# Per-parity DMA completion semaphores for the max rows and output stores, and a new order for the TensorE prologue around the first Q/K projection and the output-bias matmuls

A Trainium2 kernel in raw Bass, reviewed for correctness before it was run.

## The reference

~~~python
import numpy as np
import jax
import jax.numpy as jnp
def _softmax(x, axis=-1):
    return jax.nn.softmax(x, axis=axis)
def _gelu(x):
    return jax.nn.gelu(x, approximate=True)
def _silu(x):
    return jax.nn.silu(x)
def _sigmoid(x):
    return jax.nn.sigmoid(x)
def _layernorm(x, axis=-1, eps=1e-05):
    m = jnp.mean(x, axis=axis, keepdims=True)
    v = jnp.var(x, axis=axis, keepdims=True)
    return (x - m) / jnp.sqrt(v + eps)
def _scatter_add(tgt, idx, src, axis=0):
    return tgt.at[idx].add(src)
def _segment_sum(src, seg, n):
    return jax.ops.segment_sum(src, seg, n)
kernel_name = 'mk_conv_seq_d1_conv_nhwc128_r2_e515cf'
def setup_inputs(seed: int=0):
    np.random.seed(seed)
    _w = jnp.asarray
    def _rec_inputs():
        import jax
        import jax.numpy as jnp
        _gk = jax.random.key(seed)
        x = -0.0002928 + 1 * jax.random.normal(jax.random.fold_in(_gk, 1), (8, 32, 32, 64), jnp.float32)
        return x
    x = _rec_inputs()
    def _L0_conv_setup():
        import jax, jax.numpy as jnp
        import numpy as np
        GROUPS = 8
        EPS = 1e-05
        def group_norm(x, gamma, beta):
            B, H, W, C = x.shape
            g = GROUPS
            xg = x.reshape(B, H, W, g, C // g)
            mean = jnp.mean(xg, axis=(1, 2, 4), keepdims=True)
            var = jnp.var(xg, axis=(1, 2, 4), keepdims=True)
            xg = (xg - mean) / jnp.sqrt(var + EPS)
            return gamma * xg.reshape(B, H, W, C) + beta
        key = jax.random.key(seed)
        ks = jax.random.split(key, 6)
        B, H, W, C = (8, 32, 32, 64)
        s = 1.0 / np.sqrt(C)
        return {'x': jax.random.normal(ks[0], (B, H, W, C), jnp.float32), 'gamma': jnp.ones((C,), jnp.float32), 'beta': jnp.zeros((C,), jnp.float32), 'wq': jax.random.normal(ks[1], (C, C), jnp.float32) * s, 'bq': jnp.zeros((C,), jnp.float32), 'wk': jax.random.normal(ks[2], (C, C), jnp.float32) * s, 'bk': jnp.zeros((C,), jnp.float32), 'wv': jax.random.normal(ks[3], (C, C), jnp.float32) * s, 'bv': jnp.zeros((C,), jnp.float32), 'wp': jax.random.normal(ks[4], (C, C), jnp.float32) * s, 'bp': jnp.zeros((C,), jnp.float32)}
    _L0_conv_all = _L0_conv_setup()
    _L0_conv_in = {k: v for k, v in _L0_conv_all.items() if k in ('gamma', 'beta', 'wq', 'bq', 'wk', 'bk', 'wv', 'bv', 'wp', 'bp')}
    del _L0_conv_all
    return {'x': x, 'L0_conv_gamma': _L0_conv_in['gamma'], 'L0_conv_beta': _L0_conv_in['beta'], 'L0_conv_wq': _L0_conv_in['wq'], 'L0_conv_bq': _L0_conv_in['bq'], 'L0_conv_wk': _L0_conv_in['wk'], 'L0_conv_bk': _L0_conv_in['bk'], 'L0_conv_wv': _L0_conv_in['wv'], 'L0_conv_bv': _L0_conv_in['bv'], 'L0_conv_wp': _L0_conv_in['wp'], 'L0_conv_bp': _L0_conv_in['bp']}
def reference(x, L0_conv_gamma, L0_conv_beta, L0_conv_wq, L0_conv_bq, L0_conv_wk, L0_conv_bk, L0_conv_wv, L0_conv_bv, L0_conv_wp, L0_conv_bp):
    import jax
    import jax.numpy as jnp
    def _L0_conv_ref(x, gamma, beta, wq, bq, wk, bk, wv, bv, wp, bp):
        import jax, jax.numpy as jnp
        import numpy as np
        GROUPS = 8
        EPS = 1e-05
        def group_norm(x, gamma, beta):
            B, H, W, C = x.shape
            g = GROUPS
            xg = x.reshape(B, H, W, g, C // g)
            mean = jnp.mean(xg, axis=(1, 2, 4), keepdims=True)
            var = jnp.var(xg, axis=(1, 2, 4), keepdims=True)
            xg = (xg - mean) / jnp.sqrt(var + EPS)
            return gamma * xg.reshape(B, H, W, C) + beta
        B, H, W, C = x.shape
        scale = jnp.asarray(C, jnp.float32) ** (-0.5)
        xn = group_norm(x, gamma, beta)
        N = H * W
        xf = xn.reshape(B, N, C)
        q = xf @ wq + bq
        k = xf @ wk + bk
        v = xf @ wv + bv
        attn = jnp.einsum('bnc,bmc->bnm', q, k) * scale
        attn = jax.nn.softmax(attn, axis=-1)
        out = jnp.einsum('bnm,bmc->bnc', attn, v)
        out = out @ wp + bp
        return (xf + out).reshape(B, H, W, C)
    def _gn(v, G=32, eps=1e-05):
        B_, H_, W_, C_ = v.shape
        g = v.reshape(B_, H_, W_, G, C_ // G)
        m = jnp.mean(g, axis=(1, 2, 4), keepdims=True)
        s = jnp.var(g, axis=(1, 2, 4), keepdims=True)
        return ((g - m) / jnp.sqrt(s + eps)).reshape(v.shape)
    def _ln_c(v, eps=1e-06):
        m = jnp.mean(v, axis=-1, keepdims=True)
        s = jnp.var(v, axis=-1, keepdims=True)
        return (v - m) / jnp.sqrt(s + eps)
    def _ln_t(v, eps=1e-05):
        m = jnp.mean(v, axis=-1, keepdims=True)
        s = jnp.var(v, axis=-1, keepdims=True)
        return (v - m) / jnp.sqrt(s + eps)
    def _to_tokens(v):
        B_, H_, W_, C_ = v.shape
        return v.reshape(B_, H_ * W_, C_)
    def _from_tokens(t, like):
        return t.reshape(like.shape)
    x = _L0_conv_ref(x, L0_conv_gamma, L0_conv_beta, L0_conv_wq, L0_conv_bq, L0_conv_wk, L0_conv_bk, L0_conv_wv, L0_conv_bv, L0_conv_wp, L0_conv_bp)
    return x
_drawn_inputs = setup_inputs
def setup_inputs(seed=0):
    import zlib
    import numpy as np
    out = dict(_drawn_inputs(seed))
    spreads = {'L0_conv_gamma': (1.0, 0.2),
     'L0_conv_beta': (0.0, 0.1),
     'L0_conv_bq': (0.0, 0.562),
     'L0_conv_bk': (0.0, 0.8),
     'L0_conv_bv': (0.0, 0.1),
     'L0_conv_bp': (0.0, 0.1)}
    factors = {}
    for name, (base, spread) in spreads.items():
        noise = np.random.default_rng([zlib.crc32(name.encode()), seed]).standard_normal(out[name].shape)
        drawn = base * np.exp(spread * noise) if base else spread * noise
        out[name] = jnp.asarray(drawn.astype(out[name].dtype))
    for name, factor in factors.items():
        out[name] = (out[name] * factor).astype(out[name].dtype)
    return out
~~~

## The kernel before

This version failed with a data race:

~~~text
PsumBankConflict: PSUM bank conflict (core 0): PE WRITE(attn) and the earlier DVE READ(attn) both use PSUM bank 6, partitions 0-31, and nothing orders them: the earlier instruction is DVE instruction #19 and engine PE is only synchronized with DVE instructions through #17. Two engines may not access one 2048-byte PSUM bank within the same 32-partition quadrant at the same time, reads included and whether or not their bytes overlap (here partitions 0-127 on DVE and 0-127 on PE): the bank is one single-ported RAM per partition and the hardware does not arbitrate. On trn2 the NEFF runs to completion and NRT reports TRAINIUM_NC_ERROR_TYPE_PSUM_COLLISION (NRT_EXEC_COMPLETED_WITH_ERR, code 1004), a colliding read can return corrupted data and a colliding Activation or DVE write is mostly dropped; measured for every pairing of a PE write, an Activation read or write and a DVE read or write in one block, clean across quadrants and across banks. Order the two with a semaphore wait, or put them on different banks. (neuron-cc's scheduler fences such pairs, in a pass concourse does not run; Tile serializes the accesses to each PSUM bank.)
Prior Instruction I-788 : DVE TensorTensor out=[dt.float32@bias_k_set:[[1, 128], [1, 1]]] in=[dt.float32@attn_set+65:[[512, 128], [1, 1]], dt.float32@packed_set+515:[[517, 128], [1, 1]]] op=AluOpType.add  update:S[bias_qk_done]++1
[cut]
~~~

~~~python
import numpy as np
import concourse.bass as bass
from concourse import mybir
from contextlib import ExitStack
def attention_block(nc, x, bp, beta, gamma, packed_in, out):
    fp32 = mybir.dt.float32
    fp32r = mybir.dt.float32r
    ALU = mybir.AluOpType
    ACT = mybir.ActivationFunctionType
    AX = mybir.AxisListType
    BATCH, HEIGHT, WIDTH, C = x.shape
    PIXELS = HEIGHT * WIDTH
    P = 128
    T = PIXELS // P
    HALF = PIXELS // 2
    PAIRS = T // 2
    NORM_GROUPS = 8
    WIDTH_OF_GROUP = C // NORM_GROUPS
    DEN_TILES = 4
    ROWS = P // DEN_TILES
    SCALE = float(C) ** -0.5
    EPS = 1e-5
    RING = 3
    SUMS = T - 1
    DMA = 16
    x_nat = x.rearrange("b h w c -> b (h w) c").rearrange("b (p t) c -> b p (t c)", p=P)
    out_nat = out.rearrange("b h w c -> b (h w) c").rearrange("b (p t) c -> b p (t c)", p=P)
    def in_all_partitions(v):
        return v.rearrange("(o c) -> o c", o=1).to_broadcast([P, C])
    ctx = ExitStack()
    with ctx:
        def sb(name, shape, dt=fp32):
            return ctx.enter_context(nc.sbuf_tensor(name, shape, dt))
        def ps(name, shape):
            return ctx.enter_context(nc.psum_tensor(name, shape, fp32))
        def sem(name):
            return ctx.enter_context(nc.semaphore(name))
        packed = sb("packed", [P, packed_in.shape[1]])
        identity = packed[:, 0:P]
        wq2 = packed[:, P:2 * P]
        wk2 = packed[:, 2 * P:3 * P]
        w_v_turned = packed[0:C, 3 * P:3 * P + C]
        w_p = packed[0:C, 3 * P + C:4 * P]
        gamma_col = packed[:, 4 * P:4 * P + 1]
        beta_col = packed[:, 4 * P + 1:4 * P + 2]
        bq_col = packed[:, 4 * P + 2:4 * P + 3]
        bk_col = packed[:, 4 * P + 3:4 * P + 4]
        bv_col = packed[0:C, 4 * P + 4:4 * P + 5]
        wq_hi = sb("wq_hi", [P, P], fp32r)
        wq_lo = sb("wq_lo", [P, P], fp32r)
        wk_hi = sb("wk_hi", [P, P], fp32r)
        wk_lo = sb("wk_lo", [P, P], fp32r)
        w_vp = sb("w_vp", [P, P])
        w_vp_s = [sb(f"w_vp_s{u}", [P, P]) for u in range(2)]
        ones = sb("ones", [P, P])
        average = sb("average", [P, P])
        minus_ones = sb("minus_ones", [P, P])
        guard = sb("guard", [P, P], fp32r)
        minus_half = sb("minus_half", [P, 1 + NORM_GROUPS])
        table_use = sb("table_use", [P, 1])
        beta_wide = sb("beta_wide", [C, P])
        bv_wide = sb("bv_wide", [C, P])
        bias_q = sb("bias_q", [P, 1])
        bias_k = sb("bias_k", [P, 1])
        bp_all = sb("bp_all", [P, C])
        beta_all = sb("beta_all", [P, C])
        gamma_all = sb("gamma_all", [P, C])
        beta_bp = sb("beta_bp", [P, C])
        bias_out = sb("bias_out", [P, C])
        x_in = [sb(f"x_in{z}", [P, T * C]) for z in range(BATCH)]
        values = [sb(f"values{z}", [P, T * C]) for z in range(BATCH)]
        residual = [sb(f"residual{z}", [P, T * C]) for z in range(BATCH)]
        sum1 = sb("sum1", [P, BATCH, NORM_GROUPS])
        sum2 = sb("sum2", [P, BATCH, NORM_GROUPS])
        var_eps = sb("var_eps", [P, BATCH, 1 + NORM_GROUPS])
        rstd = sb("rstd", [P, BATCH, 1 + NORM_GROUPS])
        gain_col = sb("gain_col", [P, BATCH])
        gain_row = sb("gain_row", [P, BATCH, C])
        chunk_max = sb("chunk_max", [P, BATCH, T])
        inv_den = sb("inv_den", [P, BATCH, T])
        squares = sb("squares", [P, T * C])
        sum2_wide = [sb(f"sum2_wide{u}", [P, P]) for u in range(2)]
        scaled = sb("scaled", [P, T * C])
        xn_hi = sb("xn_hi", [P, HALF], fp32r)
        xn_lo = sb("xn_lo", [P, HALF], fp32r)
        q_hi = [sb(f"q_hi{u}", [P, PIXELS], fp32r) for u in range(RING)]
        q_lo = [sb(f"q_lo{u}", [P, PIXELS], fp32r) for u in range(RING)]
        k_hi = [sb(f"k_hi{u}", [P, HALF], fp32r) for u in range(RING)]
        k_lo = [sb(f"k_lo{u}", [P, HALF], fp32r) for u in range(RING)]
        max_T = [sb(f"max_T{u}", [T, P], fp32r) for u in range(2)]
        max_rows = [sb(f"max_rows{u}", [P, PIXELS], fp32r) for u in range(2)]
        probs = [sb(f"probs{i}", [P, PIXELS]) for i in range(T)]
        prob_sum = [sb(f"prob_sum{u}", [P, PIXELS]) for u in range(2)]
        attn_T = [sb(f"attn_T{u}", [P, HALF]) for u in range(2)]
        den_rows = sb("den_rows", [P, PIXELS // DEN_TILES])
        y_out = [sb(f"y_out{u}", [P, T * C]) for u in range(2)]
        scores = [ps(f"scores{u}", [P, PIXELS]) for u in range(2)]
        wide = ps("wide", [P, PIXELS])
        attn = ps("attn", [P, HALF])
        misc = ps("misc", [P, HALF])
        matrices_loaded = sem("matrices_loaded")
        packed_loaded = sem("packed_loaded")
        rows_loaded = sem("rows_loaded")
        x_loaded = [sem(f"x_loaded{z}") for z in range(BATCH)]
        max_placed = sem("max_placed")
        y_stored = sem("y_stored")
        ones_done = sem("ones_done")
        average_done = sem("average_done")
        minus_done = sem("minus_done")
        guard_done = sem("guard_done")
        half_done = sem("half_done")
        zeros_done = sem("zeros_done")
        rows_cleared = sem("rows_cleared")
        wide_done = sem("wide_done")
        w_vp_made = sem("w_vp_made")
        w_vp_done = sem("w_vp_done")
        w_hi_done = sem("w_hi_done")
        w_lo_done = sem("w_lo_done")
        biases_made = sem("biases_made")
        bias_out_made = sem("bias_out_made")
        bias_qk_done = sem("bias_qk_done")
        beta_bp_done = sem("beta_bp_done")
        bias_out_done = sem("bias_out_done")
        sum1_done = sem("sum1_done")
        mean_made = sem("mean_made")
        centred_done = sem("centred_done")
        squares_done = sem("squares_done")
        sum2_done = sem("sum2_done")
        sum2_wide_done = sem("sum2_wide_done")
        var_made = sem("var_made")
        var_eps_done = sem("var_eps_done")
        rstd_done = sem("rstd_done")
        gain_done = sem("gain_done")
        gain_row_done = sem("gain_row_done")
        scaled_done = sem("scaled_done")
        residual_done = sem("residual_done")
        xT_made = sem("xT_made")
        xn_hi_done = sem("xn_hi_done")
        xn_lo_done = sem("xn_lo_done")
        q_made = sem("q_made")
        k_made = sem("k_made")
        q_hi_done = sem("q_hi_done")
        q_lo_done = sem("q_lo_done")
        k_hi_done = sem("k_hi_done")
        k_lo_done = sem("k_lo_done")
        wide_made = sem("wide_made")
        max_done = sem("max_done")
        maxT_made = sem("maxT_made")
        maxT_copied = sem("maxT_copied")
        scores_made = sem("scores_made")
        exp_done = sem("exp_done")
        pv_done = sem("pv_done")
        attn_copied = sem("attn_copied")
        sum_done = sem("sum_done")
        last_sum_done = sem("last_sum_done")
        den_made = sem("den_made")
        den_copied = sem("den_copied")
        den_turned = sem("den_turned")
        inv_done = sem("inv_done")
        w_vp_s_done = sem("w_vp_s_done")
        y_made = sem("y_made")
        y_mul_done = sem("y_mul_done")
        y_done = sem("y_done")
        def pixels(ap):
            return ap.rearrange("p (t c) -> p t c", t=T)
        def by_group(ap):
            return ap.rearrange("p (t g e) -> p g t e", t=T, g=NORM_GROUPS)
        def per_channel(ap):
            return ap.unsqueeze(1).to_broadcast([P, T, C])
        def last(b):
            return b == BATCH - 1
        def exists(b):
            return b < BATCH
        block = ctx.enter_context(nc.Block())
        @block.sync
        def _(sp):
            def load_x(z):
                sp.dma_start(x_in[z][:, :], x_nat[z]).then_inc(x_loaded[z], DMA)
            def place_max(p):
                sp.wait_ge(maxT_copied, p + 1)
                if p == 0:
                    sp.wait_ge(rows_cleared, 2)
                if p >= 2:
                    sp.wait_ge(scores_made, T * (p - 1))
                for row in (0, C):
                    sp.dma_start(max_rows[p % 2][row:row + 1, :].bitcast(fp32).rearrange("o (t q) -> o t q", t=T),
                                 max_T[p % 2][:, :].bitcast(fp32)).then_inc(max_placed, DMA)
            def store(b):
                sp.wait_ge(y_done, b + 1)
                sp.dma_start(out_nat[b], y_out[b % 2][:, :]).then_inc(y_stored, DMA)
            load_x(0)
            for part, loaded in ((slice(0, 3 * P), matrices_loaded), (slice(3 * P, None), packed_loaded)):
                sp.dma_start(packed[:, part], packed_in[:, part]).then_inc(loaded, DMA)
            load_x(1)
            for of, to in ((bp, bp_all), (beta, beta_all), (gamma, gamma_all)):
                sp.dma_start(to[:, :], in_all_partitions(of)).then_inc(rows_loaded, DMA)
            for z in range(2, BATCH):
                load_x(z)
            place_max(0)
            for b in range(BATCH):
                if b > 0:
                    store(b - 1)
                if exists(b + 1):
                    place_max(b + 1)
            store(BATCH - 1)
            sp.wait_ge(y_stored, DMA * BATCH)
        @block.gpsimd
        def _(pool):
            def rstd_of(s):
                pool.wait_ge(var_eps_done, s + 1)
                nc.gpsimd.tensor_tensor(rstd[:, s, :], var_eps[:, s, :], minus_half[:, :],
                                        ALU.pow).then_inc(rstd_done, 1)
            def gain_row_of(s):
                if s == 0:
                    pool.wait_ge(rows_loaded, 3 * DMA)
                pool.wait_ge(rstd_done, s + 1)
                nc.gpsimd.tensor_tensor(
                    gain_row[:, s, :].rearrange("p (g e) -> p g e", g=NORM_GROUPS),
                    rstd[:, s, 1:].unsqueeze(2).to_broadcast([P, NORM_GROUPS, WIDTH_OF_GROUP]),
                    gamma_all[:, :].rearrange("p (g e) -> p g e", g=NORM_GROUPS), ALU.mult).then_inc(gain_row_done, 1)
            def scale(s):
                pool.wait_ge(gain_row_done, s + 1)
                pool.wait_ge(centred_done, s + 1)
                if s > 0:
                    pool.wait_ge(residual_done, s)
                nc.gpsimd.tensor_tensor(pixels(scaled[:, :]), pixels(values[s][:, :]), per_channel(gain_row[:, s, :]),
                                        ALU.mult).then_inc(scaled_done, 1)
            def add_bias_out(s):
                if s == 0:
                    pool.wait_ge(bias_out_done, 1)
                pool.wait_ge(scaled_done, s + 1)
                nc.gpsimd.tensor_tensor(pixels(residual[s][:, :]), pixels(scaled[:, :]), per_channel(bias_out[:, :]),
                                        ALU.add).then_inc(residual_done, 1)
            def sum_probs(b, i):
                pool.wait_ge(exp_done, T * b + i + 1)
                if i == 1:
                    if b >= 2:
                        pool.wait_ge(den_made, b - 1)
                    so_far = probs[0]
                else:
                    pool.wait_ge(sum_done, SUMS * b + i - 1)
                    so_far = prob_sum[b % 2]
                nc.gpsimd.tensor_tensor(prob_sum[b % 2][:, :], so_far[:, :], probs[i][:, :],
                                        ALU.add).then_inc(sum_done, 1)
            nc.gpsimd.memset(minus_half[:, :], -0.5).then_inc(half_done, 1)
            for u in range(2):
                nc.gpsimd.memset(max_rows[u][:, :].bitcast(fp32), 0.0).then_inc(rows_cleared, 1)
            pool.wait_ge(half_done, 1)
            rstd_of(0)
            gain_row_of(0)
            scale(0)
            rstd_of(1)
            add_bias_out(0)
            gain_row_of(1)
            scale(1)
            add_bias_out(1)
            for b in range(BATCH - 1):
                s = b + 2
                sum_probs(b, 1)
                sum_probs(b, 2)
                if exists(s):
                    rstd_of(s)
                sum_probs(b, 3)
                if exists(s):
                    gain_row_of(s)
                sum_probs(b, 4)
                if exists(s):
                    scale(s)
                sum_probs(b, 5)
                if exists(s):
                    add_bias_out(s)
                sum_probs(b, 6)
                sum_probs(b, 7)
        @block.scalar
        def _(act):
            def square(s):
                act.wait_ge(centred_done, s + 1)
                if s > 0:
                    act.wait_ge(sum2_done, s)
                nc.scalar.activation(squares[:, :], values[s][:, :], ACT.Square).then_inc(squares_done, 1)
            def widen_sum2(s):
                act.wait_ge(sum2_done, s + 1)
                if s >= 2:
                    act.wait_ge(var_made, s - 1)
                nc.scalar.copy(
                    sum2_wide[s % 2][:, :].rearrange("p (h g e) -> p h g e", h=2, g=NORM_GROUPS),
                    sum2[:, s, :].unsqueeze(1).unsqueeze(3).to_broadcast([P, 2, NORM_GROUPS, WIDTH_OF_GROUP]),
                ).then_inc(sum2_wide_done, 1)
            def gain_of(s):
                act.wait_ge(rstd_done, s + 1)
                nc.scalar.activation(gain_col[:, s:s + 1], rstd[:, s, 0:1], ACT.Identity,
                                     scale=gamma_col).then_inc(gain_done, 1)
            def round_xn(s, turned):
                act.wait_ge(xT_made, s + 1)
                act.wait_ge(gain_done, s + 1)
                if s > 0:
                    act.wait_ge(q_made, s)
                    act.wait_ge(k_made, s)
                nc.scalar.activation(xn_hi[:, :], turned, ACT.Identity,
                                     scale=gain_col[:, s:s + 1]).then_inc(xn_hi_done, 1)
            def round_q(s, made_in):
                act.wait_ge(q_made, s + 1)
                if s == 0:
                    act.wait_ge(bias_qk_done, 2)
                if s >= RING:
                    act.wait_ge(scores_made, T * (s - RING + 1))
                for x_half in range(2):
                    half = slice(x_half * HALF, (x_half + 1) * HALF)
                    nc.scalar.activation(q_hi[s % RING][:, half], made_in[:, half], ACT.Identity,
                                         bias=bias_q[:, 0:1]).then_inc(q_hi_done, 1)
            def round_k(s):
                act.wait_ge(k_made, s + 1)
                nc.scalar.activation(k_hi[s % RING][:, :], misc[:, :], ACT.Identity,
                                     bias=bias_k[:, 0:1]).then_inc(k_hi_done, 1)
            def exp_tile(b, i):
                act.wait_ge(scores_made, T * b + i + 1)
                if b > 0:
                    act.wait_ge(pv_done, T * (b - 1) + i + 1)
                    act.wait_ge(sum_done, SUMS * (b - 1) + max(i, 1))
                nc.scalar.activation(probs[i][:, :], scores[i % 2][:, :], ACT.Exp, scale=SCALE).then_inc(exp_done, 1)
            def copy_attn(b):
                act.wait_ge(pv_done, T * b + T)
                if b >= 2:
                    act.wait_ge(y_made, b - 1)
                nc.scalar.copy(attn_T[b % 2][:, :], attn[:, :]).then_inc(attn_copied, 1)
            act.wait_ge(ones_done, 1)
            nc.scalar.activation(table_use[:, :], ones[:, 0:1], ACT.Exp)
            square(0)
            widen_sum2(0)
            act.wait_ge(packed_loaded, DMA)
            gain_of(0)
            round_xn(0, wide[:, 0:HALF])
            round_q(0, scores[1])
            round_k(0)
            square(1)
            widen_sum2(1)
            gain_of(1)
            round_xn(1, scores[1][:, 0:HALF])
            round_q(1, wide)
            round_k(1)
            for b in range(BATCH):
                s = b + 2
                if b > 0:
                    copy_attn(b - 1)
                if exists(s):
                    square(s)
                exp_tile(b, 0)
                if exists(s):
                    widen_sum2(s)
                for i in range(1, 5):
                    exp_tile(b, i)
                if exists(s):
                    gain_of(s)
                for i in range(5, T):
                    exp_tile(b, i)
                if exists(s):
                    round_xn(s, misc[:, :])
                    round_q(s, wide)
                    round_k(s)
            copy_attn(BATCH - 1)
        @block.vector
        def _(dve):
            def group_sums(z):
                dve.wait_ge(x_loaded[z], DMA)
                nc.vector.reduce_sum(sum1[:, z, :], by_group(x_in[z][:, :]), AX.XY).then_inc(sum1_done, 1)
            def centre(z, means):
                dve.wait_ge(mean_made, z + 1)
                mean = means.unsqueeze(1).unsqueeze(3).to_broadcast([P, T, NORM_GROUPS, WIDTH_OF_GROUP])
                nc.vector.tensor_tensor(
                    values[z][:, :].rearrange("p (t g e) -> p t g e", t=T, g=NORM_GROUPS),
                    x_in[z][:, :].rearrange("p (t g e) -> p t g e", t=T, g=NORM_GROUPS),
                    mean, ALU.subtract).then_inc(centred_done, 1)
            def square_sums(s):
                dve.wait_ge(squares_done, s + 1)
                nc.vector.reduce_sum(sum2[:, s, :], by_group(squares[:, :]), AX.XY).then_inc(sum2_done, 1)
            def add_eps(s, variances):
                dve.wait_ge(var_made, s + 1)
                nc.vector.tensor_scalar(var_eps[:, s, :], variances, EPS, None, ALU.add).then_inc(var_eps_done, 1)
            def split_xn(s, turned):
                dve.wait_ge(xn_hi_done, s + 1)
                if s > 0:
                    dve.wait_ge(q_made, s)
                    dve.wait_ge(k_made, s)
                nc.vector.scalar_tensor_tensor(xn_lo[:, :], turned, gain_col[:, s:s + 1], xn_hi[:, :].bitcast(fp32),
                                               ALU.mult, ALU.subtract).then_inc(xn_lo_done, 1)
            def split_q(s, made_in):
                if s >= RING:
                    dve.wait_ge(scores_made, T * (s - RING + 1))
                for x_half in range(2):
                    half = slice(x_half * HALF, (x_half + 1) * HALF)
                    dve.wait_ge(q_hi_done, 2 * s + x_half + 1)
                    nc.vector.scalar_tensor_tensor(q_lo[s % RING][:, half], made_in[:, half], bias_q[:, 0:1],
                                                   q_hi[s % RING][:, half].bitcast(fp32), ALU.add,
                                                   ALU.subtract).then_inc(q_lo_done, 1)
            def split_k(s):
                dve.wait_ge(k_hi_done, s + 1)
                nc.vector.scalar_tensor_tensor(k_lo[s % RING][:, :], misc[:, :], bias_k[:, 0:1],
                                               k_hi[s % RING][:, :].bitcast(fp32), ALU.add,
                                               ALU.subtract).then_inc(k_lo_done, 1)
            def reduce_chunk(p, j, made_in):
                dve.wait_ge(wide_made, T * p + j + 1)
                nc.vector.reduce_max(chunk_max[:, p, j:j + 1], made_in[:, :], AX.X).then_inc(max_done, 1)
            def copy_maxT(p, made_in):
                dve.wait_ge(maxT_made, p + 1)
                if p >= 2:
                    dve.wait_ge(max_placed, 2 * DMA * (p - 1))
                nc.vector.tensor_copy(max_T[p % 2][:, :], made_in[0:T, 0:P]).then_inc(maxT_copied, 1)
            def copy_den(b):
                dve.wait_ge(den_made, b + 1)
                nc.vector.tensor_copy(den_rows[:, :], misc[:, 0:PIXELS // DEN_TILES]).then_inc(den_copied, 1)
            def invert(b):
                dve.wait_ge(den_turned, b + 1)
                turned = misc[:, 0:2 * P:ROWS].rearrange("p (k a c) -> p k a c", k=2, a=2)
                nc.vector.reciprocal(inv_den[:, b, :].rearrange("p (c k a) -> p k a c", c=2, k=2),
                                     turned).then_inc(inv_done, 1)
            def scale_w_vp(b):
                if b >= 2:
                    dve.wait_ge(y_made, b - 1)
                if b == 0:
                    dve.wait_ge(gain_done, 1)
                    dve.wait_ge(w_vp_done, 2)
                nc.vector.tensor_scalar(w_vp_s[b % 2][:, :], w_vp[:, :], gain_col[:, b:b + 1], None,
                                        ALU.mult).then_inc(w_vp_s_done, 1)
            def divide(b):
                dve.wait_ge(y_made, b + 1)
                dve.wait_ge(inv_done, b + 1)
                nc.vector.tensor_tensor(pixels(misc[:, :]), pixels(misc[:, :]),
                                        inv_den[:, b, :].unsqueeze(2).to_broadcast([P, T, C]),
                                        ALU.mult).then_inc(y_mul_done, 1)
            def finish(b):
                dve.wait_ge(y_mul_done, b + 1)
                dve.wait_ge(residual_done, b + 1)
                if b >= 2:
                    dve.wait_ge(y_stored, DMA * (b - 1))
                nc.vector.tensor_tensor(y_out[b % 2][:, :], misc[:, :], residual[b][:, :],
                                        ALU.add).then_inc(y_done, 1)
            def sum_last(b, i):
                dve.wait_ge(exp_done, T * b + i + 1)
                if i == 1:
                    dve.wait_ge(den_made, b - 1)
                    so_far = probs[0]
                else:
                    dve.wait_ge(last_sum_done, i - 1)
                    so_far = prob_sum[b % 2]
                nc.vector.tensor_tensor(prob_sum[b % 2][:, :], so_far[:, :], probs[i][:, :],
                                        ALU.add).then_inc(last_sum_done, 1)
            nc.vector.memset(average[:, :], 1.0 / (PIXELS * WIDTH_OF_GROUP)).then_inc(average_done, 1)
            nc.vector.memset(ones[:, :], 1.0).then_inc(ones_done, 1)
            nc.vector.memset(minus_ones[:, :], -1.0).then_inc(minus_done, 1)
            nc.vector.memset(w_vp[:, :], 0.0).then_inc(zeros_done, 1)
            dve.wait_ge(minus_done, 1)
            nc.vector.tensor_copy(guard[:, :], minus_ones[:, :]).then_inc(guard_done, 1)
            group_sums(0)
            centre(0, misc[:, 0:NORM_GROUPS])
            dve.wait_ge(matrices_loaded, DMA)
            nc.vector.tensor_copy(wq_hi[:, :], wq2).then_inc(w_hi_done, 1)
            nc.vector.tensor_copy(wk_hi[:, :], wk2).then_inc(w_hi_done, 1)
            square_sums(0)
            add_eps(0, misc[:, 0:1 + NORM_GROUPS])
            dve.wait_ge(w_hi_done, 2)
            nc.vector.tensor_tensor(wq_lo[:, :], wq2, wq_hi[:, :].bitcast(fp32), ALU.subtract).then_inc(w_lo_done, 1)
            nc.vector.tensor_tensor(wk_lo[:, :], wk2, wk_hi[:, :].bitcast(fp32), ALU.subtract).then_inc(w_lo_done, 1)
            dve.wait_ge(packed_loaded, DMA)
            nc.vector.tensor_copy(beta_wide[:, :], beta_col[0:C, :].to_broadcast([C, P])).then_inc(wide_done, 1)
            nc.vector.tensor_copy(bv_wide[:, :], bv_col.to_broadcast([C, P])).then_inc(wide_done, 1)
            dve.wait_ge(w_vp_made, 1)
            dve.wait_ge(zeros_done, 1)
            for rows in (slice(0, C), slice(C, P)):
                nc.vector.tensor_copy(w_vp[rows, rows], attn[rows, 0:C]).then_inc(w_vp_done, 1)
            dve.wait_ge(biases_made, 1)
            nc.vector.tensor_tensor(bias_q[:, :], attn[:, C:C + 1], bq_col, ALU.add).then_inc(bias_qk_done, 1)
            nc.vector.tensor_tensor(bias_k[:, :], attn[:, C + 1:C + 2], bk_col, ALU.add).then_inc(bias_qk_done, 1)
            split_xn(0, wide[:, 0:HALF])
            group_sums(1)
            dve.wait_ge(bias_qk_done, 2)
            split_q(0, scores[1])
            split_k(0)
            reduce_chunk(0, 0, wide)
            reduce_chunk(0, 1, scores[0])
            dve.wait_ge(rows_loaded, 3 * DMA)
            nc.vector.tensor_tensor(beta_bp[:, :], beta_all[:, :], bp_all[:, :], ALU.add).then_inc(beta_bp_done, 1)
            centre(1, misc[:, 0:NORM_GROUPS])
            reduce_chunk(0, 2, wide)
            reduce_chunk(0, 3, scores[0])
            dve.wait_ge(beta_bp_done, 1)
            dve.wait_ge(bias_out_made, 1)
            nc.vector.tensor_tensor(bias_out[:, :], attn[:, P:P + C], beta_bp[:, :],
                                    ALU.add).then_inc(bias_out_done, 1)
            square_sums(1)
            reduce_chunk(0, 4, wide)
            reduce_chunk(0, 5, scores[0])
            add_eps(1, misc[:, 0:1 + NORM_GROUPS])
            reduce_chunk(0, 6, wide)
            reduce_chunk(0, 7, scores[0])
            copy_maxT(0, misc)
            split_xn(1, scores[1][:, 0:HALF])
            split_q(1, wide)
            split_k(1)
            group_sums(2)
            centre(2, misc[:, 0:NORM_GROUPS])
            for b in range(BATCH):
                p, s, z = b + 1, b + 2, b + 3
                if last(b):
                    copy_den(b - 1)
                    sum_last(b, 1)
                    invert(b - 1)
                    scale_w_vp(b - 1)
                    sum_last(b, 2)
                    divide(b - 1)
                    sum_last(b, 3)
                    finish(b - 1)
                    for i in range(4, T):
                        sum_last(b, i)
                    break
                reduce_chunk(p, 0, wide)
                if exists(s):
                    square_sums(s)
                reduce_chunk(p, 1, wide)
                reduce_chunk(p, 2, wide)
                if exists(s):
                    add_eps(s, misc[:, 0:1 + NORM_GROUPS])
                if b > 0:
                    copy_den(b - 1)
                reduce_chunk(p, 3, wide)
                reduce_chunk(p, 4, wide)
                if b > 0:
                    invert(b - 1)
                    scale_w_vp(b - 1)
                reduce_chunk(p, 5, wide)
                if b > 0:
                    divide(b - 1)
                reduce_chunk(p, 6, wide)
                if b > 0:
                    finish(b - 1)
                reduce_chunk(p, 7, wide)
                if exists(s):
                    split_xn(s, misc[:, :])
                copy_maxT(p, misc)
                if exists(z):
                    group_sums(z)
                if exists(s):
                    split_q(s, wide)
                    split_k(s)
                if exists(z):
                    centre(z, misc[:, 0:NORM_GROUPS])
            copy_den(BATCH - 1)
            invert(BATCH - 1)
            scale_w_vp(BATCH - 1)
            divide(BATCH - 1)
            finish(BATCH - 1)
        @block.tensor
        def _(pe):
            def group_means(z):
                pe.wait_ge(sum1_done, z + 1)
                nc.tensor.matmul(misc[:, 0:NORM_GROUPS], average[:, :], sum1[:, z, :], start=True,
                                 stop=True).then_inc(mean_made, 1)
            def group_variances(s):
                pe.wait_ge(sum2_wide_done, s + 1)
                nc.tensor.matmul(misc[:, 0:1], sum2_wide[s % 2][:, :], average[:, 0:1], start=True, stop=True)
                nc.tensor.matmul(misc[:, 1:1 + NORM_GROUPS], average[:, :], sum2[:, s, :], start=True,
                                 stop=True).then_inc(var_made, 1)
            def transpose_x(s, to):
                pe.wait_ge(centred_done, s + 1)
                for tt in range(PAIRS):
                    turned = nc.tensor.transpose(to[:, tt * P:(tt + 1) * P], values[s][:, tt * P:(tt + 1) * P],
                                                 identity)
                turned.then_inc(xT_made, 1)
            def project_q(s, to):
                pe.wait_ge(xn_lo_done, s + 1)
                for w, xn, first, final in ((wq_hi, xn_hi, True, False), (wq_lo, xn_hi, False, False),
                                            (wq_hi, xn_lo, False, True)):
                    for x_half in range(2):
                        rows, half = slice(x_half * C, (x_half + 1) * C), slice(x_half * HALF, (x_half + 1) * HALF)
                        product = nc.tensor.matmul(to[:, half], w[rows, :], xn[rows, :], start=first, stop=final)
                product.then_inc(q_made, 1)
            def project_k(s):
                pe.wait_ge(xn_lo_done, s + 1)
                nc.tensor.matmul(misc[:, :], wk_hi[:, :], xn_hi[:, :], start=True, stop=False)
                nc.tensor.matmul(misc[:, :], wk_lo[:, :], xn_hi[:, :], start=False, stop=False)
                nc.tensor.matmul(misc[:, :], wk_hi[:, :], xn_lo[:, :], start=False, stop=True).then_inc(k_made, 1)
            def max_chunk(p, j, to):
                chunk = slice(j * P, (j + 1) * P)
                for r in range(2):
                    rows, half = slice(r * C, (r + 1) * C), slice(r * HALF, (r + 1) * HALF)
                    product = nc.tensor.matmul(to[:, half], q_hi[p % RING][rows, chunk], k_hi[p % RING][rows, :],
                                               start=True, stop=True)
                product.then_inc(wide_made, 1)
            def next_max_chunk(p, j):
                if not exists(p):
                    return
                if j == 0:
                    pe.wait_ge(q_lo_done, 2 * p + 2)
                    pe.wait_ge(k_hi_done, p + 1)
                else:
                    pe.wait_ge(max_done, T * p + j)
                max_chunk(p, j, wide)
            def transpose_max(p):
                pe.wait_ge(max_done, T * p + T)
                nc.tensor.matmul(misc[0:T, 0:P], chunk_max[:, p, :], identity, start=True,
                                 stop=True).then_inc(maxT_made, 1)
            def score_tile(b, i):
                tt, flip = divmod(i, 2)
                u, tile = b % RING, slice(tt * P, (tt + 1) * P)
                if i == 0:
                    pe.wait_ge(q_lo_done, 2 * b + 2)
                    pe.wait_ge(k_lo_done, b + 1)
                    pe.wait_ge(max_placed, 2 * DMA * (b + 1))
                if T * b + i >= 2:
                    pe.wait_ge(exp_done, T * b + i - 1)
                for step in range(4):
                    for x_half in range(2):
                        r = x_half ^ flip
                        rows, half = slice(r * C, (r + 1) * C), slice(x_half * HALF, (x_half + 1) * HALF)
                        keys = (k_hi[u][rows, tile], k_lo[u][rows, tile], k_hi[u][rows, tile], guard[rows, :])[step]
                        queries = (q_hi[u], q_hi[u], q_lo[u], max_rows[b % 2])[step]
                        product = nc.tensor.matmul(scores[flip][:, half], keys, queries[rows, half],
                                                   start=(step == 0), stop=(step == 3))
                product.then_inc(scores_made, 1)
            def weigh_values(b, i):
                tt, flip = divmod(i, 2)
                pe.wait_ge(exp_done, T * b + i + 1)
                if i == 0 and b > 0:
                    pe.wait_ge(attn_copied, b)
                for x_half in range(2):
                    t = 2 * tt + (x_half ^ flip)
                    product = nc.tensor.matmul(attn[x_half * C:(x_half + 1) * C, :], values[b][:, t * C:(t + 1) * C],
                                               probs[i][:, x_half * HALF:(x_half + 1) * HALF], start=(i == 0),
                                               stop=(i == T - 1), skip_group_check=True)
                product.then_inc(pv_done, 1)
            def denominators(b):
                if last(b):
                    pe.wait_ge(last_sum_done, SUMS)
                else:
                    pe.wait_ge(sum_done, SUMS * (b + 1))
                n = PIXELS // DEN_TILES
                for g in range(DEN_TILES):
                    product = nc.tensor.matmul(misc[g * ROWS:(g + 1) * ROWS, 0:n], ones[:, 0:ROWS],
                                               prob_sum[b % 2][:, g * n:(g + 1) * n], start=True, stop=True)
                product.then_inc(den_made, 1)
            def turn_denominators(b):
                pe.wait_ge(den_copied, b + 1)
                for k in range(2):
                    turned = nc.tensor.transpose(misc[:, k * P:(k + 1) * P], den_rows[:, k * P:(k + 1) * P], identity)
                turned.then_inc(den_turned, 1)
            def project_outcome(b):
                pe.wait_ge(attn_copied, b + 1)
                pe.wait_ge(w_vp_s_done, b + 1)
                pe.wait_ge(inv_done, b + 1)
                for tt in range(PAIRS):
                    product = nc.tensor.matmul(misc[:, tt * P:(tt + 1) * P], attn_T[b % 2][:, tt * P:(tt + 1) * P],
                                               w_vp_s[b % 2][:, :], start=True, stop=True)
                product.then_inc(y_made, 1)
            def keep_warm(to, products):
                for _ in range(products):
                    nc.tensor.matmul(to[:, 0:P], ones[:, :], ones[:, :], start=True, stop=True)
            pe.wait_ge(ones_done, 1)
            keep_warm(scores[0], 6)
            pe.wait_ge(average_done, 1)
            group_means(0)
            pe.wait_ge(matrices_loaded, DMA)
            transpose_x(0, wide)
            pe.wait_ge(packed_loaded, DMA)
            for rows in (slice(0, C), slice(C, P)):
                product = nc.tensor.matmul(attn[rows, 0:C], w_v_turned, w_p, start=True, stop=True)
            product.then_inc(w_vp_made, 1)
            nc.tensor.matmul(attn[:, C:C + 1], wq2[0:C, :], beta_col[0:C, :], start=True, stop=True)
            nc.tensor.matmul(attn[:, C + 1:C + 2], wk2, beta_col, start=True, stop=True).then_inc(biases_made, 1)
            keep_warm(scores[0], 3)
            group_variances(0)
            keep_warm(scores[0], 4)
            pe.wait_ge(wide_done, 2)
            pe.wait_ge(w_vp_done, 2)
            nc.tensor.matmul(attn[:, P:P + C], beta_wide[:, :], w_vp[0:C, 0:C], start=True, stop=False)
            nc.tensor.matmul(attn[:, P:P + C], bv_wide[:, :], w_p, start=False, stop=True).then_inc(bias_out_made, 1)
            pe.wait_ge(w_lo_done, 2)
            project_q(0, scores[1])
            pe.wait_ge(var_eps_done, 1)
            project_k(0)
            pe.wait_ge(q_hi_done, 2)
            pe.wait_ge(k_hi_done, 1)
            max_chunk(0, 0, wide)
            max_chunk(0, 1, scores[0])
            pe.wait_ge(k_lo_done, 1)
            group_means(1)
            pe.wait_ge(max_done, 1)
            max_chunk(0, 2, wide)
            pe.wait_ge(max_done, 2)
            max_chunk(0, 3, scores[0])
            pe.wait_ge(q_lo_done, 2)
            transpose_x(1, scores[1])
            pe.wait_ge(max_done, 3)
            max_chunk(0, 4, wide)
            pe.wait_ge(max_done, 4)
            max_chunk(0, 5, scores[0])
            group_variances(1)
            pe.wait_ge(max_done, 5)
            max_chunk(0, 6, wide)
            pe.wait_ge(max_done, 6)
            max_chunk(0, 7, scores[0])
            pe.wait_ge(var_eps_done, 2)
            transpose_max(0)
            project_q(1, wide)
            pe.wait_ge(maxT_copied, 1)
            project_k(1)
            pe.wait_ge(k_hi_done, 2)
            pe.wait_ge(k_lo_done, 2)
            group_means(2)
            pe.wait_ge(guard_done, 1)
            pe.wait_ge(bias_out_done, 1)
            for b in range(BATCH):
                p, s, z = b + 1, b + 2, b + 3
                next_max_chunk(p, 0)
                score_tile(b, 0)
                score_tile(b, 1)
                next_max_chunk(p, 1)
                score_tile(b, 2)
                score_tile(b, 3)
                next_max_chunk(p, 2)
                if exists(s):
                    group_variances(s)
                if b > 0:
                    if exists(s):
                        pe.wait_ge(var_eps_done, s + 1)
                    else:
                        pe.wait_ge(maxT_copied, min(p, BATCH))
                        pe.wait_ge(k_hi_done, BATCH)
                        pe.wait_ge(k_lo_done, BATCH)
                    denominators(b - 1)
                weigh_values(b, 0)
                weigh_values(b, 1)
                next_max_chunk(p, 3)
                score_tile(b, 4)
                score_tile(b, 5)
                next_max_chunk(p, 4)
                if b > 0:
                    turn_denominators(b - 1)
                weigh_values(b, 2)
                weigh_values(b, 3)
                if b > 0:
                    project_outcome(b - 1)
                next_max_chunk(p, 5)
                score_tile(b, 6)
                next_max_chunk(p, 6)
                score_tile(b, 7)
                if exists(s):
                    if b > 0:
                        pe.wait_ge(y_done, b)
                    else:
                        pe.wait_ge(var_eps_done, s + 1)
                    transpose_x(s, misc)
                next_max_chunk(p, 7)
                weigh_values(b, 4)
                weigh_values(b, 5)
                if exists(p):
                    if exists(s):
                        pe.wait_ge(xn_lo_done, s + 1)
                    else:
                        pe.wait_ge(y_done, b)
                    transpose_max(p)
                if exists(s):
                    project_q(s, wide)
                    pe.wait_ge(maxT_copied, p + 1)
                    project_k(s)
                weigh_values(b, 6)
                weigh_values(b, 7)
                if exists(z):
                    pe.wait_ge(k_hi_done, s + 1)
                    pe.wait_ge(k_lo_done, s + 1)
                    group_means(z)
            pe.wait_ge(y_done, BATCH - 1)
            denominators(BATCH - 1)
            turn_denominators(BATCH - 1)
            project_outcome(BATCH - 1)
def kernel(**inputs):
    import numpy as _np
    import concourse.bacc as _bacc
    from concourse import mybir as _mybir
    from concourse.bass_utils import run_bass_kernel_spmd as _run
    nc = _bacc.Bacc("TRN2", target_bir_lowering=False, num_devices=1)
    of = {name.removeprefix("L0_conv_"): _np.ascontiguousarray(a) for name, a in inputs.items()}
    channels = of["x"].shape[-1]
    identity = _np.eye(2 * channels, dtype=_np.float32)
    wq_four = _np.concatenate([_np.concatenate([of["wq"], of["wq"]], axis=1)] * 2)
    nothing = _np.zeros_like(of["wk"])
    wk_blocks = _np.concatenate([_np.concatenate([of["wk"], nothing], axis=1),
                                 _np.concatenate([nothing, of["wk"]], axis=1)])
    turned = _np.concatenate([of["wv"].T, of["wp"]], axis=1)
    columns = [_np.concatenate([of[name], of[name]])[:, None] for name in ("gamma", "beta", "bq", "bk", "bv")]
    of["packed"] = _np.concatenate([identity, wq_four, wk_blocks, _np.concatenate([turned, turned])] + columns, axis=1)
    arrays, args = {}, []
    for name in ("x", "bp", "beta", "gamma", "packed"):
        arrays[f"in_{name}_dram"] = of[name]
        args.append(nc.dram_tensor(f"in_{name}_dram", of[name].shape, _mybir.dt.from_np(of[name].dtype),
                                   kind="ExternalInput").ap())
    shape = of["x"].shape
    out = nc.dram_tensor("out_0_dram", shape, _mybir.dt.float32, kind="ExternalOutput").ap()
    attention_block(nc, *args, out)
    r = _run(nc, [arrays], core_ids=[0])
    return r.results[0]["out_0_dram"]
~~~

## The change

The change gives each of the two max-row buffers and each of the two output buffers its own completion semaphore, so every wait counts only the DMAs of its own slot. It also moves the first batch's Q and K projections ahead of the output-bias matmuls on TensorE. A wait on `bias_qk_done` now stands before those matmuls, so the `attn` bank is written again only after VectorE has read the Q and K bias columns from it. The projections start earlier, and the small bias product fills time while the projections are being rounded.

~~~diff
--- before.py
+++ after.py
@@ -101,10 +101,10 @@
         matrices_loaded = sem("matrices_loaded")
         packed_loaded = sem("packed_loaded")
         rows_loaded = sem("rows_loaded")
         x_loaded = [sem(f"x_loaded{z}") for z in range(BATCH)]
-        max_placed = sem("max_placed")
-        y_stored = sem("y_stored")
+        max_placed = [sem(f"max_placed{u}") for u in range(2)]
+        y_stored = [sem(f"y_stored{u}") for u in range(2)]
         ones_done = sem("ones_done")
         average_done = sem("average_done")
         minus_done = sem("minus_done")
         guard_done = sem("guard_done")
@@ -183,12 +183,12 @@
                 if p >= 2:
                     sp.wait_ge(scores_made, T * (p - 1))
                 for row in (0, C):
                     sp.dma_start(max_rows[p % 2][row:row + 1, :].bitcast(fp32).rearrange("o (t q) -> o t q", t=T),
-                                 max_T[p % 2][:, :].bitcast(fp32)).then_inc(max_placed, DMA)
+                                 max_T[p % 2][:, :].bitcast(fp32)).then_inc(max_placed[p % 2], DMA)
             def store(b):
                 sp.wait_ge(y_done, b + 1)
-                sp.dma_start(out_nat[b], y_out[b % 2][:, :]).then_inc(y_stored, DMA)
+                sp.dma_start(out_nat[b], y_out[b % 2][:, :]).then_inc(y_stored[b % 2], DMA)
             load_x(0)
             for part, loaded in ((slice(0, 3 * P), matrices_loaded), (slice(3 * P, None), packed_loaded)):
                 sp.dma_start(packed[:, part], packed_in[:, part]).then_inc(loaded, DMA)
             load_x(1)
@@ -202,9 +202,10 @@
                     store(b - 1)
                 if exists(b + 1):
                     place_max(b + 1)
             store(BATCH - 1)
-            sp.wait_ge(y_stored, DMA * BATCH)
+            for u in range(2):
+                sp.wait_ge(y_stored[u], DMA * (BATCH // 2))
         @block.gpsimd
         def _(pool):
             def rstd_of(s):
                 pool.wait_ge(var_eps_done, s + 1)
@@ -402,9 +403,9 @@
                 nc.vector.reduce_max(chunk_max[:, p, j:j + 1], made_in[:, :], AX.X).then_inc(max_done, 1)
             def copy_maxT(p, made_in):
                 dve.wait_ge(maxT_made, p + 1)
                 if p >= 2:
-                    dve.wait_ge(max_placed, 2 * DMA * (p - 1))
+                    dve.wait_ge(max_placed[p % 2], 2 * DMA * (p // 2))
                 nc.vector.tensor_copy(max_T[p % 2][:, :], made_in[0:T, 0:P]).then_inc(maxT_copied, 1)
             def copy_den(b):
                 dve.wait_ge(den_made, b + 1)
                 nc.vector.tensor_copy(den_rows[:, :], misc[:, 0:PIXELS // DEN_TILES]).then_inc(den_copied, 1)
@@ -430,9 +431,9 @@
             def finish(b):
                 dve.wait_ge(y_mul_done, b + 1)
                 dve.wait_ge(residual_done, b + 1)
                 if b >= 2:
-                    dve.wait_ge(y_stored, DMA * (b - 1))
+                    dve.wait_ge(y_stored[b % 2], DMA * (b // 2))
                 nc.vector.tensor_tensor(y_out[b % 2][:, :], misc[:, :], residual[b][:, :],
                                         ALU.add).then_inc(y_done, 1)
             def sum_last(b, i):
                 dve.wait_ge(exp_done, T * b + i + 1)
@@ -603,9 +604,9 @@
                 u, tile = b % RING, slice(tt * P, (tt + 1) * P)
                 if i == 0:
                     pe.wait_ge(q_lo_done, 2 * b + 2)
                     pe.wait_ge(k_lo_done, b + 1)
-                    pe.wait_ge(max_placed, 2 * DMA * (b + 1))
+                    pe.wait_ge(max_placed[b % 2], 2 * DMA * (b // 2 + 1))
                 if T * b + i >= 2:
                     pe.wait_ge(exp_done, T * b + i - 1)
                 for step in range(4):
                     for x_half in range(2):
@@ -667,16 +668,17 @@
             nc.tensor.matmul(attn[:, C + 1:C + 2], wk2, beta_col, start=True, stop=True).then_inc(biases_made, 1)
             keep_warm(scores[0], 3)
             group_variances(0)
             keep_warm(scores[0], 4)
+            pe.wait_ge(w_lo_done, 2)
+            project_q(0, scores[1])
+            pe.wait_ge(var_eps_done, 1)
+            project_k(0)
+            pe.wait_ge(bias_qk_done, 2)
             pe.wait_ge(wide_done, 2)
             pe.wait_ge(w_vp_done, 2)
             nc.tensor.matmul(attn[:, P:P + C], beta_wide[:, :], w_vp[0:C, 0:C], start=True, stop=False)
             nc.tensor.matmul(attn[:, P:P + C], bv_wide[:, :], w_p, start=False, stop=True).then_inc(bias_out_made, 1)
-            pe.wait_ge(w_lo_done, 2)
-            project_q(0, scores[1])
-            pe.wait_ge(var_eps_done, 1)
-            project_k(0)
             pe.wait_ge(q_hi_done, 2)
             pe.wait_ge(k_hi_done, 1)
             max_chunk(0, 0, wide)
             max_chunk(0, 1, scores[0])
~~~

## The check

The check is the build for the chip, then a run in the instruction-level simulator with its race detector on. The run must end, and the outputs must be finite and agree with the reference within bounds. The ways it can end:

A. it passes
B. a data race: two accesses to the same memory (SBUF, PSUM or DRAM) that nothing orders, a PSUM bank conflict among them
C. a semaphore race: a wait that different increments can meet, or an increment or clear that is not ordered with a wait and can change what the wait sees
D. deadlock or hang: instructions wait on each other for ever, whether the build finds the cycle, the simulator stops, or the run times out
E. NaN or inf turns up in an output or on the way
F. wrong values: finite, but they differ from the reference by more than the check allows
G. a read of memory that was never written or still holds another tile's data, or an access out of bounds
H. the build refuses the kernel: no space, an operand or instruction that the hardware rules do not allow, or a check of the builder such as low-precision accumulation
I. the chip stops the program with an error

## The review, before the run

**`attn` bank (6) in the prologue.** This is the bank that failed. The bias-out matmuls into `attn[:, P:P + C]` now follow `pe.wait_ge(bias_qk_done, 2)`, which covers both VectorE bias adds (#18 and #19). `project_q(0)` has also already waited for `xn_lo_done` 1, a later VectorE instruction.

Just before the VectorE copies of `attn[rows, 0:C]` the only TensorE semaphore waited for is `w_vp_made`, while TensorE next writes columns C and C+1 of the same bank. `add_eps(0)` closes this. It comes earlier on VectorE and waits for `var_made` 1, which `group_variances(0)` raises after those column matmuls. `weigh_values(0, 0)` writes `attn` only after `pe.wait_ge(bias_out_done, 1)`.

**Deadlock from the move.** `project_q(0)` needs `split_xn(0)`, which needs `round_xn(0)` and the VectorE work before it. That work needs `w_vp_made`, `biases_made` and `var_made`, all issued earlier on TensorE. VectorE waits for `bias_out_made` only after `reduce_chunk(0, 3)`, and no TensorE step before the bias-out matmuls depends on that wait. No cycle.

**Other banks in the prologue.**
- `scores[1]`: `project_q(0)`, then `round_q` and `split_q` per half (separate banks, gated by `q_hi_done`), then `transpose_x(1)` after `q_lo_done` 2. Safe.
- `wide`: `max_chunk(0, 0)` follows `xn_lo_done` 1; later chunks follow `max_done`. Safe.
- `misc`: `project_k(0)` follows `var_eps_done` 1, `group_means(1)` follows `k_lo_done` 1, and `transpose_max(0)` follows `var_eps_done` 2. Safe.

**`max_placed[u]`.** Each placement adds 2×16.
- `score_tile` waits for 32·(b//2+1): 32 for b=0 and 1, 128 for b=7 (placements 1, 3, 5, 7).
- `copy_maxT(p)` waits for 32·(p//2): 32 at p=2 and 3, 96 at p=7.
- `place_max(p+2)` is issued only after `maxT_copied` p+3 and `scores_made` T·(p+1). Both consumers of the earlier count have passed by then, so increments of two placements never mix. Every wait is for the full count, as the Trainium skill's DMA page requires.

**`y_stored[u]`.** `finish(b)` waits for 16·(b//2): 16 at b=2 and 3, 48 at b=7. `store(b)` follows `finish(b)` through `y_done`. SP ends on 64 per parity, which is four stores each.

**Main loop, `misc`.**
- The order is variances, `add_eps`, denominators, `copy_den`, transpose, `invert`, outcome, `divide`/`finish`, `transpose_x`, `split_xn`, `transpose_max`, `copy_maxT`, `project_k`, `round_k`/`split_k`, means, `centre`.
- Each TensorE write waits, directly or through ScalarE, for the previous reader.
- At b=6 and b=7 the `else` branches use `maxT_copied` 7 and 8 with `k_hi_done`/`k_lo_done` 8, then `y_done` 6 before `transpose_max(7)`. All are reachable.

**Reused buffers.**
- `scores`: tile n waits for exp n−1, counted from one. Correct.
- `probs`: `pv_done` and `sum_done` 7(b−1)+max(i,1). Correct.
- `prob_sum`: `den_made` b−1, including the VectorE sums of batch 7.
- Q/K ring of three: `scores_made` T·(s−2), with `round_k`/`split_k` behind it in program order.
- `xn_hi`/`xn_lo`, `sum2_wide`, `squares`, `den_rows`, `attn_T`, `w_vp_s`, `y_out`: each is gated by its last reader.

**Layout and numerics.** The parity layout agrees between scores, values and denominators; `inv_den` index 4c+2k+a equals token slot t. `max_rows` is zeroed apart from rows 0 and 64, so `guard` subtracts the max once. A rounded max cancels in the softmax. The hi/lo split drops only lo·lo.

The two `start=True` halves of `attn` lie in different quadrants, where the skill's PSUM page says accumulation groups are independent. Shapes and operands are unchanged from a version that built; only two semaphores are added.

**Least trust.** The long `misc` chain past the old failure point deserves the least trust, because the previous run stopped before reaching it. Hand tracing found an ordering for every pair.

A 0.86, B 0.06, C 0.02, D 0.02, E 0.005, F 0.02, G 0.005, H 0.005, I 0.005

Forecast: A

## The result

The version passed the check. It also gave the right result on a Trainium2 chip.

## Why

**The bank that failed.** The earlier run stopped on bank 6: a TensorE write to `attn` against VectorE instruction #19, with TensorE synchronized only through #17. Counting VectorE instructions from the first memset, #16 and #17 are the two copies into `w_vp`, #18 is the `bias_q` add and #19 the `bias_k` add. The tool prints #19 as the add reading `attn_set+65`, which is column C + 1. So `pe.wait_ge(w_vp_done, 2)` reached exactly #17. The next `attn` writes on TensorE were the bias-out matmuls into `attn[:, P:P + C]`. Their columns are disjoint from 64 and 65, but the bank and partitions are the same.

The new version has `pe.wait_ge(bias_qk_done, 2)` before those matmuls, and both adds increment that semaphore. A count of 1 on that wait would, by itself, have left #19 uncovered. The matmuls also come after `project_q(0)`, whose wait on `xn_lo_done` 1 is met by `split_xn(0)`, VectorE instruction #20. The move may therefore have been enough alone, as may the wait in the old place. Neither was run separately.

**The other `attn` accesses.** Just before the two copies the only TensorE semaphore waited for is `w_vp_made`, while TensorE goes on to write columns C and C + 1. Earlier on VectorE, `add_eps(0, ...)` waits for `var_made` 1. TensorE raises that in `group_variances(0)`, after both column matmuls. The copies therefore start after those writes. The last VectorE read, into `bias_out`, is ordered before `weigh_values(0, 0)` by `pe.wait_ge(bias_out_done, 1)`.

**No cycle from the move.** In TensorE order the bias-out matmuls precede `max_chunk(0, 0, wide)`. On VectorE, `dve.wait_ge(bias_out_made, 1)` stands after `reduce_chunk(0, 3, scores[0])` and before `reduce_chunk(0, 4, wide)`. Had the matmuls been moved below `pe.wait_ge(max_done, 5)`, TensorE would already stop at `group_variances(1)`, which needs `square_sums(1)` through `sum2_done` and `sum2_wide_done`, and VectorE would hold that back behind `bias_out_made`. That variant was not run.

**Output stores.** Under the old single semaphore, `finish(2)` waited for 16 while stores 0 and 1 could both be in flight. Their partial increments could add to 16 before store 0 had landed. Now it waits `dve.wait_ge(y_stored[b % 2], DMA * (b // 2))`: 16 on slot 0. Store 2 cannot add to that slot earlier, because `store(2)` follows `finish(2)` through `y_done`. At most one store per slot is in flight, and SP ends on 64 per slot, four stores each. The old form never got far enough to show whether the detector would object.

**Max rows.** Each placement adds 32. `score_tile` waits for 32·(b // 2 + 1), which is 32 at b = 0 and 1 and 128 at b = 7. `copy_maxT(p)` waits for 32·(p // 2), which is 32 at p = 2 and 96 at p = 7. Keeping the old `b + 1` on the split semaphore would ask for 64 at b = 1, while slot 1 has then received only 32 and `place_max(3)` itself waits for the scores of batch 1, so TensorE would wait for ever. Placement p + 1 already depended on `score_tile(p, 0)`, through `transpose_max(p + 1)`, so this split seems to add clarity rather than a missing order.

**The `misc` chain.** The old run never reached the main loop. In the passing run the detector reported no unordered access there; the waits that order it include `pe.wait_ge(maxT_copied, p + 1)` before `project_k(s)` and `pe.wait_ge(k_lo_done, s + 1)` before `group_means(z)`.

**Numerics.** No operand changed. That the hi/lo split is accurate enough rests on the pass. The margin is not shown.

## On a chip

Here the chip run also gave the right result, but one run samples one timing of the engines and DMAs. Nothing shown says whether the simulator models the chip's `Exp` table error, which the ScalarE skill page measures at up to 165 ULP for inputs in [1, 2). Nothing shown says how chip and simulator compare in the fp32r rounding.

## The review in hindsight

The forecast was right. The deciding step was that the bias-out matmuls "now follow `pe.wait_ge(bias_qk_done, 2)`, which covers both VectorE bias adds (#18 and #19)". It checked the instruction numbers in the tool message against the new wait, instead of trusting that a wait had been added. It then tested the move for a cycle by placing `bias_out_made` in VectorE order.

One weakness is real. The review named the `misc` chain as least trusted, yet closed it with "Each TensorE write waits, directly or through ScalarE, for the previous reader" and quoted few of the lines. The claim is correct. The least obvious link is `group_variances(s)`, ordered after `centre` through `squares_done`, `sum2_done` and `sum2_wide_done` (and through the `max_done` waits, since `reduce_chunk(p, 0)` follows `centre` on VectorE), and a reader cannot check it from the review alone.

It also did not say that the `y_stored` split closes a gap in the old code at `finish(2)`.

## What to carry to other kernels

When a PSUM conflict names an instruction number, count the engine's instructions to find which wait stopped short, then check that the new wait reaches past the last access that another engine makes anywhere in that bank, not only in the same columns. When a matmul group moves across other work, find the consumer's wait in the other engine's order and confirm that nothing before the new place depends on it. When one DMA semaphore is split by slot, recompute every wait for the first, second and last trip, and confirm that the increments of the next trip's DMAs on that slot cannot help to meet a wait for the earlier count; here those DMAs are issued only after every such wait has passed.
